# A change to a kernel

A Trainium2 kernel in Tile. Each change is traced through the code before it is run; then its result is given, and at the end why.

## The inputs

From the reference program:

~~~python
kernel_name = 'mk_conv_seq_d2_conv_nchw256_6d8f5b'
~~~

The reference program's inputs, by name, type and shape:

~~~text
x: float32 [4, 256, 64, 64]
L0_conv_wq: float32 [32, 256]
L0_conv_bq: float32 [32]
L0_conv_wk: float32 [32, 256]
L0_conv_bk: float32 [32]
L0_conv_wv: float32 [256, 256]
L0_conv_bv: float32 [256]
L0_conv_gamma: float32 [1]
L1_conv_gn1_w: float32 [256]
L1_conv_gn1_b: float32 [256]
L1_conv_f_w: float32 [96, 256]
L1_conv_f_b: float32 [96]
L1_conv_v_w: float32 [96, 256]
L1_conv_v_b: float32 [96]
L1_conv_proj_w: float32 [256, 96]
L1_conv_proj_b: float32 [256]
L1_conv_sim_alpha: float32 []
L1_conv_sim_beta: float32 []
L1_conv_ls1: float32 [256]
L1_conv_gn2_w: float32 [256]
L1_conv_gn2_b: float32 [256]
L1_conv_mlp_w1: float32 [1024, 256]
L1_conv_mlp_b1: float32 [1024]
L1_conv_mlp_w2: float32 [256, 1024]
L1_conv_mlp_b2: float32 [256]
L1_conv_ls2: float32 [256]
L1_conv_dw_w: float32 [256]
L1_conv_dw_g: float32 [256]
L1_conv_dw_b: float32 [256]
L1_conv_dw_m: float32 [256]
L1_conv_dw_v: float32 [256]
L1_conv_pw_w: float32 [256, 256]
L1_conv_pw_g: float32 [256]
L1_conv_pw_b: float32 [256]
L1_conv_pw_m: float32 [256]
L1_conv_pw_v: float32 [256]
~~~

## The kernel

This version passes the check below. Parts that the changes do not touch are left out, as marked.

~~~python
from contextlib import ExitStack
import concourse.bass as bass
import concourse.tile as tile
from concourse import mybir
from concourse.masks import make_identity
from concourse._compat import with_exitstack
F32 = mybir.dt.float32
F32R = mybir.dt.float32r
AF = mybir.ActivationFunctionType
ALU = mybir.AluOpType
AX = mybir.AxisListType
P = 128
B, C, H, W = 4, 256, 64, 64
N = H * W
KC = C // P
NB = 512
NBLK = N // NB
XT = 1024
D = 32
HEADS, HD = 4, 24
ED = HEADS * HD
HID = 4 * C
GN_EPS = 1e-5
BN_EPS = 1e-3
L2_EPS = 1e-12
RG, GRP = 4, N // NB
LEAD, SLOTS = 11, 10
SEVEN = 7
QW = NB // 2
B21, B11, B12, B22 = range(4)
PAIR = slice(B11, B12 + 1), slice(B21, B22 + 1, 3)
PC = [
    "gn1_w", "gn1_b", "gn2_w", "gn2_b", "ls1", "proj_b", "ls2", "mlp_b2",
    "dw_w", "dw_g", "dw_b", "dw_m", "dw_v", "pw_g", "pw_b", "pw_m", "pw_v",
]
PV = {"b1": 0, "f_b": 8, "bq": 9, "bk": 10, "alpha": 11, "beta": 12, "gamma": 13}
NPV = 14
K_H4, K_H64, K_BD, K_POOL = 0, 4, 68, 164
NK = 676
@with_exitstack
def attention_then_cluster_block(
    ctx: ExitStack,
    tc: tile.TileContext,
    x: bass.AP,
    wqk: bass.AP,
    wv: bass.AP,
    wfv: bass.AP,
    wproj: bass.AP,
    w1: bass.AP,
    w2: bass.AP,
    wpw: bass.AP,
    pc: bass.AP,
    pv: bass.AP,
    bv: bass.AP,
    v_b: bass.AP,
    consts: bass.AP,
    out: bass.AP,
):
    nc = tc.nc
    PSUM = bass.MemoryType.PSUM
    const = ctx.enter_context(tc.tile_pool(name="const", bufs=1))
    big = ctx.enter_context(tc.tile_pool(name="big", bufs=1))
    spool = ctx.enter_context(tc.tile_pool(name="spool", bufs=3 + SLOTS))
    swap = ctx.enter_context(tc.tile_pool(name="swap", bufs=1))
    work = ctx.enter_context(tc.tile_pool(name="work", bufs=2))
    small = ctx.enter_context(tc.tile_pool(name="small", bufs=2))
    ps_s = ctx.enter_context(tc.tile_pool(name="ps_s", bufs=2, space=PSUM))
    ps_a = ctx.enter_context(tc.tile_pool(name="ps_a", bufs=1, space=PSUM))
    ps_m = ctx.enter_context(tc.tile_pool(name="ps_m", bufs=2, space=PSUM))
    dram = ctx.enter_context(tc.tile_pool(name="dram", bufs=2, space=bass.MemoryType.DRAM))
    def everywhere(dst, rows, name):
        d = dram.tile([NB], F32, tag="row", name=f"row_{name}")
        nc.sync.dma_start(out=d.rearrange("(a b) -> a b", b=D), in_=rows)
        nc.sync.dma_start(out=dst, in_=d.partition_broadcast(P))
    def load_x(b, t, dma=nc.sync):
        xb = x[b].rearrange("(k p) h w -> p k (h w)", p=P)
        xt = spool.tile([P, KC, XT], F32, tag="s", name=f"x_{b}_{t}")
        for k in range(KC):
            dma.dma_start(out=xt[:, k, :], in_=xb[:, k, t * XT : (t + 1) * XT])
        return xt
    probe = const.tile([P, 1], F32, name="probe")
    nc.gpsimd.memset(probe, 1.0)
    behind = []
    def loaded(name, ap, shape):
        t = const.tile(shape, F32, name=name)
        behind.append(lambda: nc.sync.dma_start(out=t, in_=ap))
        return t
    xs0 = [load_x(0, 0)]
    wqk_s = const.tile([P, KC, 2, D], F32, name="wqk_s")
    for k in range(KC):
        nc.scalar.dma_start(out=wqk_s[:, k], in_=wqk[k * P : (k + 1) * P, :, :D])
    wv_s = const.tile([P, KC, C], F32, name="wv_s")
    nc.sync.dma_start(out=wv_s, in_=wv.rearrange("(k p) m -> p k m", p=P))
    bqk_s = const.tile([P, 2], F32, name="bqk_s")
# ... lines 95 to 102 left out
    pc_s = const.tile([P, KC, len(PC)], F32, name="pc_s")
    nc.gpsimd.dma_start(out=pc_s, in_=pc.rearrange("(k p) n -> p k n", p=P))
    h64 = loaded("h64", consts[:, K_H64:K_BD], [P, 64])
    pool_w = const.tile([P, 8, 32], F32, name="pool_w")
# ... lines 107 to 114 left out
    def load_mix(b):
        own_w["mix"] = swap.tile([P, KC, 2, 2 * ED + 32], F32, tag="mix", name=f"mix_{b}")
        for f in range(2):
            nc.sync.dma_start(
                out=own_w["mix"][:, :, f, 16 : 16 + 2 * ED],
                in_=wfv.rearrange("(k p) m -> p k m", p=P),
            )
    fvb = const.tile([P, 2 * ED], F32, name="fvb")
    wproj_s = const.tile([ED + 1, C], F32, name="wproj_s")
# ... lines 124 to 140 left out
    ident = const.tile([P, P], F32, name="ident")
    make_identity(nc, ident)
    ones = const.tile([P, P], F32, name="ones")
    nc.gpsimd.memset(ones, 1.0)
    avg = const.tile([P, P], F32, name="avg")
    nc.gpsimd.memset(avg, 1.0 / P)
    left = const.tile([P, P], F32, name="left")
    nc.vector.tensor_tensor(left, ident, avg, ALU.subtract)
    rank = const.tile([P, 4], F32, name="rank")
    for m in range(4):
        nc.gpsimd.memset(rank[:, m : m + 1], 4.0 - m)
    def par(name, k=None):
        i = PC.index(name)
        return pc_s[:, :, i] if k is None else pc_s[:, k, i : i + 1]
    def pvc(name, p=P, off=0):
        i = PV[name] + off
        return pv_s[:p, i : i + 1]
    def rsqrt(dst, src, eps, meanwhile=lambda: None):
        nc.vector.tensor_scalar(dst, src, eps, None, ALU.add)
        nc.scalar.activation(dst, dst, AF.Sqrt)
        meanwhile()
        nc.vector.reciprocal(dst, dst)
    dw_d = const.tile([P, KC], F32, name="dw_d")
    dw_e = const.tile([P, KC], F32, name="dw_e")
    pw_s = const.tile([P, KC], F32, name="pw_s")
    pw_e = const.tile([P, KC], F32, name="pw_e")
    lsb1 = const.tile([P, KC], F32, name="lsb1")
    ab = const.tile([P, 2], F32, name="ab")
    wf_t = const.tile([ED, C], F32, name="wf_t")
    fb_w = pv_s[:ED, PV["f_b"] : PV["f_b"] + 1].to_broadcast([ED, P])
    def load_mlp(b):
        w1_s = own_w["w1"] = swap.tile([P, KC, HID], F32, tag="w1", name=f"w1_{b}")
        w2_s = own_w["w2"] = swap.tile([P, HID // P, C], F32, tag="w2", name=f"w2_{b}")
        nc.sync.dma_start(out=w1_s, in_=w1.rearrange("(k p) m -> p k m", p=P))
        nc.sync.dma_start(out=w2_s, in_=w2.rearrange("(k p) m -> p k m", p=P))
        own_w["q"] = [
            w1_s[:, k, h * HID // 2 : (h + 1) * HID // 2] for k in range(KC) for h in range(2)
        ]
    def turn_mlp():
        _, w_cd, _, w_d = own_w["q"]
        nc.gpsimd.tensor_tensor(w_cd, w_cd, w_d, ALU.add)
        nc.gpsimd.tensor_scalar(w_d, w_d, -1.0, None, ALU.mult)
    def roots():
        for s, v in ((dw_d, "dw_v"), (pw_s, "pw_v")):
            rsqrt(s, par(v), BN_EPS)
        table(AF.Exp)
# ... lines 187 to 200 left out
    def wf():
        tps = ps_m.tile([P, NB], F32, tag="m", name="wf_p")
        for k in range(KC):
            nc.tensor.transpose(
                tps[:ED, k * P : (k + 1) * P], own_w["mix"][:, k, 0, 16 : 16 + ED], ident
            )
        nc.tensor.matmul(tps[:, C : C + ED], fb_w, ident[:ED, :ED], start=True, stop=True)
        nc.scalar.copy(wf_t, tps[:ED, :C])
        nc.scalar.copy(fvb[:, :ED], tps[:, C : C + ED])
    gab = const.tile([P, 2 * KC], F32, name="gab")
    def table(f):
        nc.scalar.activation(probe, probe, f)
    def group_norm(b, which, stats, fill, between=lambda: None, meanwhile=lambda: None):
        nm = f"{which}_{b}"
        mv = small.tile([P, 2], F32, tag="mv", name=f"mv_{nm}")
        nc.vector.bn_aggr(mv, stats.rearrange("p i s -> p (i s)"))
        ps1 = ps_a.tile([P, NB], F32, tag="a0", name=f"gnm_{nm}")
# ... lines 218 to 220 left out
        dv = small.tile([P, 2], F32, tag="dv", name=f"dv_{nm}")
# ... lines 222 to 227 left out
        ps2 = ps_a.tile([P, NB], F32, tag="a1", name=f"gnv_{nm}")
        nc.tensor.matmul(ps2[:, 0:1], avg, mv[:, 1:2], start=True, stop=True)
        rstd = small.tile([P, 1], F32, tag="rstd", name=f"rstd_{nm}")
        rsqrt(rstd, ps2[:, 0:1], GN_EPS, meanwhile)
        fill(3 if which == "gn1" else 2)
        ga = small.tile([P, KC], F32, tag="ga", name=f"ga_{nm}")
        gb = small.tile([P, KC], F32, tag="gb", name=f"gb_{nm}")
# ... lines 235 to 237 left out
    def block(tiles, k, nb):
        o = (nb % 2) * NB
        return tiles[nb // 2][:, k, o : o + NB]
    class Parts:
        pass
    def attention(b, xs, ys):
        own = {}
        stats = small.tile([P, 2 * NBLK, 6], F32, tag="stats", name=f"st1_{b}")
        cells = small.tile([P, KC, NBLK, 4], F32, tag="cells", name=f"cells_{b}")
        qs, ks, slots, mxs, accs, tops, rdens, ts = {}, {}, {}, {}, {}, {}, {}, {}
        def projected(which, i, ps):
            col = 1 if which == "k" else 0
            for k in range(KC):
                for r in range(RG):
                    nc.tensor.matmul(
                        ps[r * D : (r + 1) * D],
                        wqk_s[:, k, col],
                        block(xs, k, 4 * i + r),
                        start=(k == 0),
                        stop=(k == KC - 1),
                    )
        def halves_of(which, i, hi, lo, ps, dma=nc.sync):
            col = 1 if which == "k" else 0
            if which not in own:
                own[which] = dram.tile([NBLK // RG, P, 4, NB], F32, tag=which, name=f"{which}_{b}")
# ... lines 263 to 271 left out
        def stacked(which, nb):
            i, r = divmod(nb, RG)
            return own[which][i, r * D : (r + 1) * D].rearrange("d c n -> (d c) n")
        def staged(name, which, dma=nc.sync):
            st = spool.tile([P, 4, NB], F32R, tag="s", name=f"st_{b}_{name}")
            ps = ps_s.tile([P, 2, NB], F32, tag="s", name=f"pr_{b}_{name}")
            for j, (w, i) in enumerate(which):
                projected(w, i, ps[:, j])
            for j, (w, i) in enumerate(which):
                halves_of(w, i, st[:, 2 * j], st[:, 2 * j + 1], ps[:, j], dma)
        def halved(which, i):
            ps = ps_m.tile([P, NB], F32, tag="m", name=f"{which}p_{b}_{i}")
            two = work.tile([P, 2, NB], F32R, tag="t13", name=f"hl_{which}_{b}_{i}")
            projected(which, i, ps)
            halves_of(which, i, two[:, 0], two[:, 1], ps)
        vps = {}
        def v_half(i):
            if i == 0:
                own["v"] = big.tile([P, N // P, C], F32, tag="v", name=f"v_{b}")
            if i % 2 == 0:
                vps[0] = ps_m.tile([P, 2, C], F32, tag="m", name=f"vp_{b}_{i // 2}")
# ... lines 293 to 303 left out
        def v_pair(i):
            v_half(2 * i)
            v_half(2 * i + 1)
        def q_block(nb):
            qs[nb] = work.tile([P, NB], F32R, tag="q", name=f"q_{b}_{nb}")
            nc.sync.dma_start(out=qs[nb].bitcast(F32), in_=stacked("q", nb))
        def k_unit(u):
            g = u % GRP
            ks[u] = big.tile([P, NB], F32R, tag="k", bufs=2, name=f"k_{b}_{u}")
            nc.sync.dma_start(out=ks[u].bitcast(F32), in_=stacked("k", g))
        def begun(u):
            if u in slots:
                return
            nb, g = divmod(u, GRP)
            if u + 1 < units:
                k_unit(u + 1)
            pool, tag = {SLOTS: (swap, "w1"), SLOTS + 1: (swap, "w2")}.get(
                u % (SLOTS + 2), (spool, "s")
            )
            slots[u] = pool.tile([P, 4, 2, QW], F32, tag=tag, name=f"s_{b}_{u}")
            if g == 0:
                tops[nb] = work.tile([P, 2, NB], F32, tag="top", bufs=1, name=f"top_{b}_{nb}")
        def products(u, h):
            sc = ps_s.tile([P, 2, NB], F32, tag="s", name=f"sc_{b}_{u}_{h}")
            k_s = ks[u]
            for r in range(2):
                nc.tensor.matmul(
                    sc[:, r, :],
                    k_s[:, (2 * h + r) * P : (2 * h + r + 1) * P],
                    qs[u // GRP],
                    start=True,
                    stop=True,
                )
            return sc
        def tiles(t):
            return t.rearrange("p r (h n) -> p r h n", h=2)
        def kept(u, h, sc):
            nc.scalar.copy(slots[u][:, PAIR[h]].rearrange("p h r n -> p r h n"), tiles(sc))
        held, saved = [], {}
        def highest_of(nb, src):
            top = tiles(tops[nb])
            if nb not in saved:
                saved[nb] = src
                return
            nc.vector.tensor_tensor(top, src, top if saved[nb] is None else saved[nb], ALU.max)
            saved[nb] = None
        def caught(n):
            for f in held[:n]:
                f()
            del held[:n]
        def half(u, h, kept_only=False):
            nb, g = divmod(u, GRP)
            if h == 0:
                begun(u)
# ... lines 358 to 366 left out
            return lambda: None
        def score(u, hooks=None, later=None):
            if hooks is None:
                for h in range(2):
                    half(u, h)()
                return
            begun(u)
            nb, g = divmod(u, GRP)
            s, top = slots[u], tops[nb]
            scs = [products(u, h) for h in range(2)]
            kept(u, 0, scs[0])
            hooks.append(lambda: kept(u, 1, scs[1]))
            def tile_of(h, i):
                return s[:, PAIR[h], i]
            def top_of(i):
                return top[:, i].rearrange("p (h n) -> p h n", h=2)
            for h in range(1 if g == 0 else 0, 2):
                for i in range(2):
                    later.append(
                        lambda h=h, i=i: nc.vector.tensor_tensor(
                            top_of(i), tile_of(0, i) if g == 0 else top_of(i), tile_of(h, i), ALU.max
                        )
                    )
        def fold(nb):
            caught(len(held))
            top = tops[nb]
            nc.vector.tensor_tensor(top[:, 0], top[:, 0], top[:, 1], ALU.max)
        def turned_over(nb, tp):
            top = tops.pop(nb)
            for j in range(4):
                nc.tensor.transpose(tp[:, j, :], top[:, 0, j * P : (j + 1) * P], ident)
            return tp
        def across(nb, tag="w2", tp=None):
            if tp is None:
                tp = turned_over(nb, ps_m.tile([P, 4, P], F32, tag="m", name=f"tt_{b}_{nb}"))
            mx = small.tile([P, 4], F32, tag="mx", name=f"mx_{b}_{nb}")
            nc.vector.tensor_reduce(mx, tp, AX.X, ALU.max)
            dg = work.tile([P, 4, P], F32, tag=tag, bufs=1, name=f"dg_{b}_{nb}")
# ... lines 405 to 411 left out
        def spare():
            if "few" not in own:
                own["few"] = swap.tile([P, 7, P], F32, tag="mix", name=f"few_{b}")
                nc.gpsimd.memset(own["few"][:, :3], 0.0)
            return own["few"]
# ... lines 417 to 431 left out
        def rows(one, low, dst, name):
            nc.vector.transpose(low[:D, :D], one)
            everywhere(dst, low[:16, :D], name)
        def highest(nb):
            top = tops.pop(nb)
            low = spare()[:, nb % 2]
            steps = reduced(top[:, 0], top[:, 1], low, ALU.max, nc.scalar.copy)
            next(steps)
            yield
            next(steps)
            yield
            one = next(steps)
            mb = work.tile([P, NB], F32, tag="w2", bufs=1, name=f"mr_{b}_{nb}")
            rows(one, low, mb, f"mx_{b}_{nb}")
            yield mb
        def known(mb):
            nc.scalar.copy(own["hold"][:, 0], mb)
        def spread(nb, dg):
            if nb == 0:
                own["hold"] = ps_s.tile([P, 2, NB], F32, tag="s", name=f"hold_{b}")
            nc.tensor.matmul(
                own["hold"][:, 0], ones, dg.rearrange("p j n -> p (j n)"), start=True, stop=True
            )
        def exps(u, between=lambda: None):
            s = slots[u]
            mb = own["hold"][:, 0].rearrange("p (h n) -> p h n", h=2).unsqueeze(2)
            for j in range(2):
                sh = s[:, PAIR[j]]
                nc.vector.tensor_tensor(sh, sh, mb.to_broadcast([P, 2, 2, QW]), ALU.subtract)
                if j == 0:
                    between()
            if u % GRP < SEVEN:
                b12 = own["hold"][:, 1].rearrange("p (r n) -> p r n", r=2)
                nc.scalar.activation(b12, s[:, B12], AF.Exp)
# ... lines 466 to 469 left out
        def plus(out, x, y, op=ALU.add):
            nc.gpsimd.tensor_tensor(out, x, y, op)
        def factors(u):
            nb, g = divmod(u, GRP)
            s = slots[u]
            if g == 0:
                accs[nb] = work.tile([P, 2, 2, QW], F32, tag="acc", bufs=1, name=f"acc_{b}_{nb}")
            one, both = accs[nb][:, 0], accs[nb][:, 1]
            if g >= SEVEN:
                if g == SEVEN:
                    plus(both, both, one, ALU.subtract)
                for acc, q in ((both, B11), (one, B12), (both, B21), (one, B22)):
                    eng = nc.vector if acc is one and nb == NBLK - 1 else nc.gpsimd
                    eng.tensor_tensor(acc, acc, s[:, q], ALU.add)
                return
            b12 = own["hold"][:, 1].rearrange("p (r n) -> p r n", r=2).unsqueeze(1)
            t31[u] = work.tile([P, 2, 2, QW], F32, tag="t13", name=f"t13_{b}_{u}")
            t4s[u] = work.tile([P, 2, QW], F32, tag="t4", bufs=1, name=f"t4_{b}_{u}")
# ... lines 488 to 497 left out
        def left(g):
            v = own["v"][:, RG * g : RG * (g + 1)].rearrange("p (j r) (h n) -> p j h r n", j=2, h=2)
            return v[:, 0, 0], v[:, 1, 0], v[:, 0, 1], v[:, 1, 1]
        def sums(g):
            if "sums" not in own:
                own["sums"] = [
                    spool.tile([P, GRP, 2, P], F32, tag="s", name=f"sum{j}_{b}") for j in range(3)
# ... lines 505 to 513 left out
        def weigh(u, av, part):
            g, s = u % GRP, slots[u]
            if g >= SEVEN:
                c = part // 2
                for t in (0, 1) if part % 2 == 0 else (2, 3):
                    apart = c == 1 and g == SEVEN and t == 0
                    for h in (slice(0, 1), slice(1, 2)) if apart else (slice(0, 2),):
                        nc.tensor.matmul(
# ... lines 522 to 524 left out
                            start=False,
                            stop=(g == GRP - 1 and t == RG - 1),
                        )
                return
# ... lines 529 to 549 left out
        def gather(nb):
            acc = accs.pop(nb)
            rdens[nb] = work.tile([P, NB], F32, tag="rden", bufs=1, name=f"rden_{b}_{nb}")
            for h in range(2):
                plus(rdens[nb][:, h * QW : (h + 1) * QW], acc[:, 1 - h, 0], acc[:, 1 - h, 1])
        def evict(nb, av, i):
            if i == 0:
                ts[nb] = work.tile([P, 4, QW], F32, tag="t", bufs=1, name=f"t_{b}_{nb}")
            nc.scalar.activation(
                ts[nb][:, (slice(0, 4, 3), slice(1, 3))[i]],
                av[i].rearrange("p (h n) -> p h n", h=2),
                AF.Identity,
                scale=pvc("gamma"),
            )
        def combine(nb, eng):
            t = ts[nb]
            eng.tensor_tensor(t[:, 1], t[:, 1], t[:, 0], ALU.subtract)
            eng.tensor_tensor(t[:, 3], t[:, 1], t[:, 3], ALU.subtract)
            eng.tensor_tensor(t[:, 1], t[:, 1], t[:, 2], ALU.add)
            eng.tensor_tensor(t[:, 2], t[:, 2], t[:, 3], ALU.add)
        def complete(nb, av, c):
            t = ts[nb]
            for dst, src, op in (
                ((t[:, ::3], av[2].rearrange("p (h n) -> p h n", h=2), ALU.add),),
                (
                    (t[:, 1], av[3][:, :QW], ALU.subtract),
                    (t[:, 2], av[3][:, QW:], ALU.add),
                ),
            )[c]:
                nc.vector.scalar_tensor_tensor(dst, src, pvc("gamma"), dst, ALU.mult, op)
# ... lines 580 to 592 left out
        def over(nb):
            rden = rdens[nb].rearrange("p (h n) -> p h n", h=2).unsqueeze(2)
            return rden.to_broadcast([P, 2, 2, QW])
        def leave(nb):
            t = ts[nb].rearrange("p (h k) n -> p h k n", h=2)
            nc.gpsimd.tensor_tensor(t, t, over(nb), ALU.mult)
            if "t" not in own:
                own["t"] = dram.tile([NBLK // 2, P, KC, 2, NB], F32, tag="t", name=f"att_{b}")
        def sent(nb):
            t = ts.pop(nb)
            for k in range(KC):
                nc.sync.dma_start(out=own["t"][nb // 2][:, k, nb % 2], in_=rows_of(t, k))
        def rows_of(t, k):
            return t[:, ::3] if k == 0 else t[:, 1:3]
        def load(i):
            ys.append(load_x(b, i))
        def shift(i):
            for k in range(KC):
                nc.scalar.activation(
                    ys[i][:, k], ys[i][:, k], AF.Identity, bias=gbv[:, k : k + 1]
                )
        def back(i):
            nc.gpsimd.dma_start(
                out=ys[i], in_=own["t"][i].rearrange("p k b n -> p k (b n)"), accum_op=ALU.add
            )
        def back_one(nb):
            nc.gpsimd.dma_start(
                out=block_all(nb), in_=own["t"][nb // 2][:, :, nb % 2], accum_op=ALU.add
            )
        def block_all(nb):
            o = (nb % 2) * NB
            return ys[nb // 2][:, :, o : o + NB]
        def add_one(nb):
            t = ts.pop(nb)
            for k in range(KC):
                y = block(ys, k, nb).rearrange("p (h n) -> p h n", h=2)
                nc.vector.tensor_tensor(y, y, rows_of(t, k), ALU.add)
        def seen(nb, cs=range(KC)):
            for c in cs:
                nc.vector.bn_stats(stats[:, 2 * nb + c, :], block(ys, c, nb))
        def pooled(nb):
            o = (nb % 2) * NB
            nc.vector.tensor_reduce(
                cells[:, :, nb, :],
                ys[nb // 2][:, :, o : o + NB].rearrange("p k (h a w) -> p k a h w", h=8, a=4),
                AX.XY,
                ALU.add,
            )
        units = NBLK * GRP
        dgs, t31, t4s = {}, {}, {}
        def alone():
# ... lines 644 to 652 left out
            for g in range(4):
                for f in sums(g):
                    f()
            for u in range(GRP):
                if u == 0:
                    begun(0)
# ... lines 659 to 663 left out
                if u < 6:
                    v_pair(u + GRP)
                if u > 1:
                    next(rest, None)
# ... lines 668 to 671 left out
            tp = turned_over(0, ps_m.tile([P, 4, P], F32, tag="m", name=f"tt_{b}_0"))
            half(GRP, 0)
            v_pair(14)
            dgs["dg"] = across(0, "w2", tp)
            spread(0, dgs["dg"])
            v_pair(15)
            wf()
            half(GRP, 1)
            exps(0)
            factors(0)
        def maximum():
            dgs["dg"] = across(0, "t")
        def first():
            spread(0, dgs["dg"])
        at = {}
        todo = [(p, h) for p in range(GRP + 1, units) for h in range(2)]
        for u in range(units):
            three = u in (1, 3, 9, 11)
            for part in (0, 1, 3) if three else (0, 2) if u else (1, 3):
                if todo:
                    p, h = todo.pop(0)
                    assert p <= u + LEAD
                    at[u, part] = p, h, three or not u
        assert not todo
        def due(u, part):
            if (u, part) not in at:
                return []
            p, h, kept_only = at[u, part]
            fs = [half(p, h, kept_only)]
            if h and p % GRP == GRP - 1:
                fs.append(lambda: fold(p // GRP))
            return fs
        def weighting(next_x, fill, early, begin):
# ... lines 705 to 723 left out
            for u in range(units):
                nb, g = divmod(u, GRP)
                more = nb + 1 < NBLK
                ripe = more and nb and g == 5
                short = nb == 0 and g == 6
                if g == 0:
                    done, av = av, [
                        pool.tile([P, NB], F32, tag=tag, name=f"av{c}_{b}_{nb}")
# ... lines 732 to 734 left out
                    ]
                maxima = due(u, 0)
                if g == SEVEN:
                    evict(nb, av, 0)
                    evict(nb, av, 1)
                    if nb < NBLK - 2:
                        combine(nb, nc.gpsimd)
                    gather(nb)
                if g + 1 < GRP or more:
                    exps(u + 1)
                if g == SEVEN and nb >= NBLK - 2:
                    combine(nb, nc.vector)
                for f in maxima:
                    f()
                if nb < 2 or g == 6:
# ... lines 750 to 768 left out
                if short:
                    two = ps_s.tile([P, 2, NB], F32, tag="s", name=f"tt_{b}_{nb + 1}")
# ... lines 771 to 774 left out
                if short:
                    dgs["dg"] = across(nb + 1, "w2", tp)
                if g == GRP - 1 and not more:
                    complete(nb, av, 0)
                if u == units - 2:
                    back_one(NBLK - 2)
                maxima = due(u, 2)
                if more and nb and g == GRP - 2:
                    known(mb)
                if g + 1 < GRP or more:
                    factors(u + 1)
                if ripe:
                    next(peak)
                    mb = next(peak)
                for f in maxima:
                    f()
                if (u, 0) not in at or (u, 1) in at:
                    caught(1)
                if u in views:
# ... lines 794 to 805 left out
                weigh(u, av, 3)
                if g == 3 and nb + 2 < NBLK:
                    q_block(nb + 2)
                if g == GRP - 1 and more:
                    complete(nb, av, 0)
                tail(u)
            nb = NBLK - 1
            table(AF.Sqrt)
            two = ps_s.tile([P, 2, NB], F32, tag="s", name=f"den_{b}_{nb}")
# ... lines 815 to 825 left out
            rec = work.tile([P, P], F32, tag="top", bufs=1, name=f"rec_{b}_{nb}")
# ... lines 827 to 846 left out
        parts.factors, parts.sums = factors, [lambda g=g, i=i: sums(g)[i]() for g in range(SEVEN) for i in range(4)]
        parts.score, parts.fold, parts.q_block, parts.k_unit = score, fold, q_block, k_unit
        parts.maximum, parts.first, parts.exps, parts.half = maximum, first, exps, half
        parts.projections = [lambda i=i: v_half(i) for i in range(N // P)]
# ... lines 851 to 855 left out
    def cluster(b, ys, stats, cells, rest, fill, gelu, nxt, maxima, turn):
        pool = small.tile([P, KC, 4, 4], F32, tag="pool", bufs=1, name=f"pool_{b}")
        def pooling():
            rows = cells.rearrange("p k (r two) a -> p k r two a", two=2)
            nc.vector.tensor_tensor(pool, rows[:, :, :, 0], rows[:, :, :, 1], ALU.add)
            nc.vector.tensor_scalar(pool, pool, 1.0 / 256, None, ALU.mult)
        ga, gb = group_norm(b, "gn1", stats, fill, rest, pooling)
        xns, mix = {}, own_w["mix"]
        def norm(nb):
            xns[nb] = xn = work.tile(
                [P, KC, NB], F32, tag=("t", "acc")[nb % 2], bufs=1, name=f"xn1_{b}_{nb}"
            )
            for k in range(KC):
                dst = xn[:, k, :].rearrange("p (f h w) -> p f h w", f=2, h=8)
                src = block(ys, k, nb).rearrange("p (h f w) -> p f h w", h=8, f=2)
                a, s = ga[:, k : k + 1], gb[:, k : k + 1]
                if nb < 2 and k == 0:
                    nc.vector.tensor_scalar(dst, src, a, s, ALU.mult, ALU.add)
                else:
                    nc.scalar.activation(dst, src, AF.Identity, scale=a, bias=s)
# ... lines 876 to 879 left out
        pcen = ps_a.tile([P, NB], F32, tag="a0", name=f"pcen_{b}")
# ... lines 881 to 888 left out
        cen = small.tile([P, 2, 2, 2, 2], F32, tag="cen", bufs=1, name=f"cen_{b}")
# ... lines 890 to 898 left out
        scr = work.tile([P, 2 * NB], F32, tag="top", bufs=1, name=f"scr_{b}")
# ... lines 900 to 914 left out
        wc = ps_a.tile([P, 4, 64], F32, tag="a1", name=f"wc_{b}")
        lens = ps_a.tile([P, NB], F32, tag="a0", name=f"len_{b}")
# ... lines 917 to 931 left out
        dot_b = small.tile([P, 64], F32, tag="dotb", bufs=1, name=f"dotb_{b}")
# ... lines 933 to 935 left out
        vf = [
            spool.tile([P, 2, 4, 2 * ED], F32, tag="s", name=f"vf_{b}_{i}") for i in range(4)
        ]
        prns = [small.tile([P, 64], F32, tag="prn", name=f"prn_{b}_{f}") for f in range(2)]
        sgs = [
            work.tile([P, NB // 2], F32, tag=f"w{f}", bufs=1, name=f"sg_{b}_{f}") for f in range(2)
        ]
        sim = spool.tile([P, 8, 4, 32], F32, tag="s", name=f"sim_{b}")
        nc.gpsimd.memset(sim[:, :, :, 16:], 0.0)
        nc.gpsimd.memset(sim[:, :, :, 16:17], 1.0)
        def folded(t):
            return t.rearrange("p (q j s) -> p q j s", q=2, j=8)
        def quad(t):
            return t.rearrange("p (c m) -> p c m", m=4)
        def over_m(t):
            return t.unsqueeze(2).to_broadcast([P, 64, 4])
        def similar(f):
            sg = sgs[f]
            rsqrt(prns[f], prns[f], L2_EPS, lambda: table(AF.Gelu_apprx_tanh))
            nc.vector.tensor_tensor(quad(sg), quad(sg), over_m(prns[f]), ALU.mult)
            nc.scalar.activation(sg, sg, AF.Tanh, scale=ab[:, 0:1], bias=ab[:, 1:2])
            if f == 0:
                gelu(0)
                table(AF.Sqrt)
        def affine(f):
            nc.vector.tensor_scalar(sgs[f], sgs[f], 0.5, 0.5, ALU.mult, ALU.add)
        def largest(f):
            sg, o, best = sgs[f], oh[:, f * 256 : (f + 1) * 256], bests[f]
            nc.vector.tensor_reduce(best, quad(sg), AX.X, ALU.max)
            nc.vector.tensor_tensor(quad(o), quad(sg), over_m(best), ALU.is_equal)
            nc.vector.tensor_tensor(
                quad(o), quad(o), rank.unsqueeze(1).to_broadcast([P, 64, 4]), ALU.mult
            )
            nc.vector.tensor_reduce(best, quad(o), AX.X, ALU.max)
            nc.vector.tensor_tensor(quad(o), quad(o), over_m(best), ALU.is_equal)
        def weights(f):
            s = sim[:, :, 2 * f : 2 * f + 2, :16].rearrange("p j q s -> p q j s")
            nc.vector.tensor_tensor(
                s, folded(sgs[f]), folded(oh[:, f * 256 : (f + 1) * 256]), ALU.mult
            )
        later = {6: lambda: similar(0)}
        def count(f):
            nc.vector.tensor_reduce(
                bests[0].rearrange("p (q s) -> p q s", q=4)[:, 2 * f : 2 * f + 2],
                folded(oh[:, f * 256 : (f + 1) * 256]).rearrange("p q j s -> p q s j"),
                AX.X,
                ALU.add,
            )
        def heads(nb):
            fh, o = nb // 4, nb % 4
            f = vf[nb // 2][:, nb % 2, :, :ED]
            (nc.gpsimd if nb < NBLK - 1 else nc.vector).tensor_tensor(f, f, f, ALU.mult)
            nc.vector.tensor_reduce(
                prns[fh].rearrange("p (q j h) -> p q j h", q=2, j=8)[:, :, 2 * o : 2 * o + 2],
                f.rearrange("p (g j) (h e) -> p g j h e", g=2, h=HEADS),
                AX.X,
                ALU.add,
            )
        for nb in range(NBLK):
            fh, o = nb // 4, nb % 4
            if 1 < nb + 1 < NBLK:
                norm(nb + 1)
            if nb in later:
                later[nb]()
            xn = xns.pop(nb)
            ps = ps_s.tile([P, 2, 2, C], F32, tag="s", name=f"fv_{b}_{nb}")
            for j in range(4):
# ... lines 1003 to 1028 left out
        agg_p = ps_a.tile([P, NB], F32, tag="a0", name=f"agg_{b}")
        def summed(w, first):
            for j in range(8):
                for q in range(4):
                    nc.tensor.matmul(
                        agg_p[q * 32 : (q + 1) * 32, :ED],
                        w(j, q),
                        vf[2 * (q // 2) + j // 4][:, (j // 2) % 2, 2 * (q % 2) + j % 2, ED:],
                        start=(first and j == 0),
                        stop=(not first and j == 7),
                    )
        fill(4 if nxt else 2)
        heads(NBLK - 1)
        similar(1)
        fill(0 if nxt else 2)
# ... lines 1044 to 1057 left out
        cnt_p = ps_a.tile([P, NB], F32, tag="a1", name=f"cnt_{b}")
# ... lines 1059 to 1063 left out
        sim_t = work.tile([P, 2, NB], F32, tag="t", bufs=1, name=f"simt_{b}")
        def turned(hb):
            tp = ps_s.tile([P, 2, NB], F32, tag="s", name=f"tp_{b}_{hb}")[:, 0, :]
            for j in range(4):
                nc.tensor.transpose(
                    tp[:, j * P : (j + 1) * P],
                    sim[:, 4 * hb + j].rearrange("p q s -> p (q s)"),
                    ident,
                )
            nc.scalar.copy(sim_t[:, hb], tp)
        turned(0)
        aggt = ps_a.tile([P, NB], F32, tag="a1", name=f"aggt_{b}")
# ... lines 1076 to 1085 left out
        gp = ps_a.tile([P, NB], F32, tag="a0", name=f"gp_{b}")
# ... lines 1087 to 1093 left out
        g_s = work.tile([P, C], F32, tag="acc", bufs=1, name=f"g_{b}")
        nc.scalar.copy(g_s, gp[:, :C])
        fill(0 if nxt else 1)
        stats2 = small.tile([P, 2 * NBLK, 6], F32, tag="stats", name=f"st2_{b}")
        pieces = {}
        def seen(hb, c):
            for q in range(4):
                nc.vector.bn_stats(stats2[:, 4 * q + 2 * hb + c, :], pieces[hb, c, q])
        def products(*jobs):
# ... lines 1103 to 1111 left out
            for (hb, c, q), bank in jobs:
                y = pieces[hb, c, q] = ys[2 * (q // 2) + hb][:, c, :].rearrange(
                    "p (h f w) -> p f h w", h=16, f=2
                )[:, q % 2]
                if c == 0:
                    nc.vector.scalar_tensor_tensor(
                        y,
                        bank.rearrange("p (h w) -> p h w", h=16),
                        par("ls1", c),
                        y,
                        ALU.mult,
                        ALU.add,
                    )
                else:
                    add = work.tile(
                        [P, NB], F32, tag=f"w{(4 * hb + q) % 3}", bufs=1, name=f"cl_{b}_{hb}_{q}"
                    )
                    nc.scalar.activation(add, bank, AF.Identity, scale=par("ls1", c))
                    nc.gpsimd.tensor_tensor(
                        y, add.rearrange("p (h w) -> p h w", h=16), y, ALU.add
                    )
        def pair(hb, c, q):
            two = ps_s.tile([P, 2, NB], F32, tag="s", name=f"op_{b}_{hb}_{c}_{q}")
            return [((hb, c, q + i), two[:, i, :]) for i in range(2)]
        def single(hb, c, q):
            return (hb, c, q), ps_a.tile(
                [P, NB], F32, tag=f"a{q % 2}", name=f"op_{b}_{hb}_{c}_{q}"
            )
        products(*pair(0, 0, 0), *pair(0, 0, 2), single(0, 1, 0), single(0, 1, 1))
        seen(0, 0)
        fill(2)
        products(single(0, 1, 2), single(0, 1, 3), *pair(1, 0, 0), *pair(1, 0, 2))
        fill(2)
        products(single(1, 1, 0), single(1, 1, 1), *pair(1, 1, 2))
        seen(0, 1)
        seen(1, 0)
        seen(1, 1)
        if not nxt:
            fill(6)
            return stats2
        nxt.q_block(0)
        nxt.k_unit(0)
        fill(1)
        copies = []
        nxt.score(0, copies, maxima)
        copies.pop()()
        return stats2
    def late_block(b, y, gab):
        nb = NBLK - 1
        ob = out[b].rearrange("(k p) h w -> p k (h w)", p=P)
        held = {}
        def begin():
            held["x"] = spool.tile([P, 2, KC, NB], F32, tag="s", name=f"xl_{b}")
            held["y"] = spool.tile([P, 2, KC, NB], F32, tag="s", name=f"yl_{b}")
            for k in range(KC):
                nc.gpsimd.tensor_copy(held["y"][:, 0, k], y[k])
                nc.scalar.activation(
                    held["x"][:, 0, k],
                    y[k],
                    AF.Identity,
                    scale=gab[:, k : k + 1],
                    bias=gab[:, KC + k : KC + k + 1],
                )
            x = held["x"]
            nc.gpsimd.tensor_tensor(x[:, 1, 0], x[:, 0, 0], x[:, 0, 1], ALU.subtract)
        def hidden(j):
            return held["h", j // 4][:, j % 4]
        def first(j, k):
            if k == 0:
                if j % 4 == 0:
                    held["h", j // 4] = spool.tile([P, 4, NB], F32, tag="s", name=f"hl_{b}_{j}")
                held["p"] = ps_m.tile([P, NB], F32, tag="m", name=f"hlp_{b}_{j}")
            x = held["x"]
            nc.tensor.matmul(
                held["p"],
                own_w["w1"][:, k, j * P : (j + 1) * P],
                x[:, 1, 0] if k and j >= 4 else x[:, 0, k],
                start=(k == 0),
                stop=(k == KC - 1),
            )
            if k:
                nc.scalar.activation(hidden(j), held["p"], AF.Identity, bias=pvc("b1", P, j))
        def gelu(i):
            for j in range(4 * i, 4 * i + 4):
                nc.scalar.activation(hidden(j), hidden(j), AF.Gelu_apprx_tanh)
        def second(j, c):
            if j == 0:
                held["a", c] = ps_m.tile([P, NB], F32, tag="m", name=f"mol_{b}_{c}")
            nc.tensor.matmul(
# ... lines 1201 to 1206 left out
            if j == HID // P - 1:
                t = work.tile([P, NB], F32, tag=f"w{c}", bufs=1, name=f"tl_{b}_{c}")
# ... lines 1209 to 1220 left out
        def last(c, k):
            if k == 0:
                held["p"] = ps_m.tile([P, NB], F32, tag="m", name=f"pwl_{b}_{c}")
# ... lines 1224 to 1246 left out
    def quarters_w2():
        t = own_w["w2"]
        return t[:, :h_n, :P], t[:, h_n:, :P], t[:, :h_n, P:], t[:, h_n:, P:]
    def turn_w2(b, kept):
        a11, _, a21, a22 = quarters_w2()
        w7 = work.tile([P, h_n, P], F32, tag="rden", bufs=1, name=f"w2_7_{b}")
        nc.gpsimd.tensor_tensor(w7, a21, a11, ALU.subtract)
        s1 = work.tile([P, h_n, P], F32, tag="q", name=f"w2_1_{b}") if kept else a21
        nc.gpsimd.tensor_tensor(s1, a21, a22, ALU.subtract)
        s2 = work.tile([P, h_n, P], F32, tag="q", name=f"w2_2_{b}")
        nc.gpsimd.tensor_tensor(s2, s1, a11, ALU.subtract)
        return s1, s2, w7
    def mlp(b, ys, stats2, fill, nxt, blocks, turned, maxima):
        W_A, W_CD, W_B, W_D = own_w["q"]
# ... lines 1261 to 1263 left out
        w_bcd, w_bac, w_abcd = (
            work.tile([P, HID // 2], F32, tag=f"w{i}", bufs=1, name=f"{n}_{b}")
# ... lines 1266 to 1270 left out
        few = swap.tile([P, h_n + 3, P], F32, tag="mix", name=f"w2_3_{b}")
# ... lines 1272 to 1278 left out
        HB = NB // 2
        def norm(nb, eng):
            pairs[nb] = pr = spool.tile([P, 2, KC, NB], F32, tag="s", name=f"xn2_{b}_{nb}")
            def scaled(k):
                nc.vector.tensor_scalar(
                    pr[:, 0, k, :],
                    block(ys, k, nb),
                    ga[:, k : k + 1],
                    gb[:, k : k + 1],
                    ALU.mult,
                    ALU.add,
                )
            def parts():
                rest = factors(eng, pr[:, 0], pr[:, 1])
                scaled(0)
                if nb == 0:
                    next(rest)
                scaled(1)
                yield
                yield from rest
# ... lines 1299 to 1301 left out
        def quarters(t):
            return t[:, 0, :HB], t[:, 0, HB:], t[:, 1, :HB], t[:, 1, HB:]
        def less(zs, eng):
            eng.tensor_tensor(zs[:, 0, 1], zs[:, 1, 0], zs[:, 1, 1], ALU.subtract)
        def last(nb, beside, eng, ready=False):
            zs = pairs.pop(nb)
            if not ready:
                less(zs, eng)
            if beside:
                ps = [
                    ps_m.tile([P, NB], F32, tag="m", name=f"pw{c}_{b}_{nb}") for c in range(KC)
                ]
            else:
                two = ps_s.tile([P, 2, NB], F32, tag="s", name=f"pw_{b}_{nb}")
# ... lines 1316 to 1328 left out
        def rectified(c, o_s, src):
            nc.scalar.activation(
                o_s, src, AF.Relu, scale=pw_s[:, c : c + 1], bias=pw_e[:, c : c + 1]
            )
        def leave(nb, c, o_s):
            nc.sync.dma_start(out=ob[:, c, nb * NB : (nb + 1) * NB], in_=o_s)
        def factors(eng, src, dst):
            e, f, g, h = quarters(src)
            t2, t4, t3, _ = quarters(dst)
            yield eng.tensor_tensor(f, f, e, ALU.subtract)
            yield eng.tensor_tensor(t2, h, f, ALU.subtract)
            yield eng.tensor_tensor(t3, e, t2, ALU.subtract)
            yield eng.tensor_tensor(t4, t2, g, ALU.subtract)
        def left_factors():
            yield nc.gpsimd.tensor_tensor(pw_abcd, pw_q[1], pw_q[0], ALU.subtract)
            yield nc.gpsimd.tensor_tensor(pw_bac, pw_abcd, pw_q[3], ALU.add)
            yield nc.gpsimd.tensor_tensor(pw_bcd, pw_q[2], pw_abcd, ALU.subtract)
        for _ in norm(0, nc.vector):
            pass
        def product(out, w, j, x):
            nc.tensor.matmul(out, w[:, j * P : (j + 1) * P], x, start=True, stop=True)
        def second(nb, acc, hs, j):
            for i, c in ((0, 0), (1, 0), (1, 1), (0, 1)):
                jj = j + h_n * i
                yield nc.tensor.matmul(
                    acc[c],
                    w2_s[:, jj, c * P : (c + 1) * P],
                    hs[:, i],
                    start=(j == 0 and i == c),
                    stop=(j == h_n - 1 and i != c),
                )
# ... lines 1360 to 1363 left out
            def q(bank, half, a, t, start=False, stop=False):
                return nc.tensor.matmul(
                    bank[:, half * HB : (half + 1) * HB], a[:, j], t, start=start, stop=stop
                )
# ... lines 1368 to 1388 left out
        def early(nb, acc):
            yb = block(ys, 0, nb)
            nc.scalar.copy(quarters(pairs[nb][:, 1])[0], acc[1][:, :HB])
            nc.vector.scalar_tensor_tensor(yb, acc[0], par("ls2", 0), yb, ALU.mult, ALU.add)
        def first(nb, j, todo, slots, meanwhile=lambda: None):
            hs = work.tile([P, 2, NB], F32, tag=("t", "acc")[j % 2], bufs=1, name=f"hs_{b}_{nb}_{j}")
            def gelu(i, src):
                nc.scalar.activation(
                    src, src, AF.Gelu_apprx_tanh, bias=pvc("b1", P, j + 4 * (i > 1))
                )
            ws = [
                w[:, j * P : (j + 1) * P] for w in (W_A, w_abcd, W_CD, w_bac, w_bcd, W_B, W_D)
            ]
            seven(f"{nb}_{j}", ws, pairs[nb][:, 0], pairs[nb][:, 1], quarters(hs), gelu, todo, slots, meanwhile)
            return hs
        def pointwise(nb):
            zs = pairs.pop(nb)
            outs, spent = quarters(zs[:, 1]), quarters(zs[:, 0])
            dst = outs[0], spent[0], spent[2], outs[3]
            def done(i, src):
                c = i // 2
                rectified(c, outs[i], src)
                if i % 2 == 0:
                    leave(nb, c, zs[:, 1, c])
            ws = (pw_q[0], pw_abcd, pw_q[1], pw_bac, pw_bcd, pw_q[2], pw_q[3])
            seven(f"{nb}_pw", ws, zs[:, 1], zs[:, 0], dst, done, iter(()), (0,) * 4)
        def seven(n, ws, src, sums, dst, act, todo, slots, meanwhile=lambda: None):
# ... lines 1416 to 1419 left out
            def banks(i):
                return ps_s.tile([P, 2, NB], F32, tag="s", name=f"h{i}_{b}_{n}")
            def plus(dst, ps, term):
                nc.vector.tensor_tensor(dst, ps, term, ALU.add)
                if drips:
                    drips.pop(0)()
            def mo(i):
                for _ in range(slots[i]):
                    next(todo, None)
            def product(out, w, x):
                nc.tensor.matmul(out, w, x, start=True, stop=True)
# ... lines 1431 to 1462 left out
            def relu(c):
                nc.scalar.activation(
                    pairs[nb][:, 1, c, :],
                    block(ys, c, nb),
                    AF.Relu,
                    scale=dw_d[:, c : c + 1],
                    bias=dw_e[:, c : c + 1],
                )
            def scaled(y, term, c):
                nc.vector.scalar_tensor_tensor(y, term, par("ls2", c), y, ALU.mult, ALU.add)
            if len(acc) == KC:
                for c in range(KC):
                    scaled(block(ys, c, nb), acc[c], c)
                    relu(c)
                return
            _, _, z, w = acc
            p7, p5, p6, p4 = (t[:, i * HB : (i + 1) * HB] for t in (z, w) for i in range(2))
            own = pairs[nb][:, 1]
            d1, d2, d3, d4 = quarters(own)
            y0, y1 = block(ys, 0, nb), block(ys, 1, nb)
            nc.vector.tensor_tensor(d4, p6, d1, ALU.add)
            nc.vector.tensor_tensor(d3, p7, d4, ALU.add)
            nc.vector.tensor_tensor(d2, p5, d4, ALU.add)
            scaled(y1[:, HB:], p5, 1)
            scaled(y1[:, :HB], p4, 1)
            drips.append(lambda: scaled(y0, own[:, 0], 0))
            drips.extend([lambda: None] * 3)
            drips.append(
                lambda: scaled(
                    y1.rearrange("p (x n) -> p x n", x=2),
                    d3.unsqueeze(1).to_broadcast([P, 2, HB]),
                    1,
                )
            )
            hooks.append(lambda: relu(0))
            return lambda: relu(1)
        hooks, drips = [], []
        def hook():
            while hooks:
                hooks.pop(0)()
        def rest():
            if maxima:
                maxima.pop(0)()
        acc, todo, slots = None, iter(()), (0,) * 4
        own = ahead = iter(())
        at = {(u, 3): u for u in range(1, 7)} | {(7, 2): 7}
        if blocks < NBLK:
            at |= {(6, 1): 6, (6, 2): 7}
            del at[6, 3]
        for nb in range(blocks):
            end = nb == blocks - 1
            for j in range(4):
                if j > 1:
                    rest()
                if end and j == 3:
                    rest()
                    rest()
                pw = (lambda: last(nb - 1, True, nc.gpsimd)) if end and j == 2 else lambda: None
                hs = first(nb, j, todo, slots, pw)
                if nb == 0 and j == 0:
                    fill(N)
                if j > 1 or end:
                    rest()
                if nxt and nb:
                    for _ in range(2 if j == 0 else 1):
                        if nxt.sums:
                            nxt.sums.pop(0)()
                if j == 0:
                    if nb:
                        rectify = finish(nb - 1, acc)
                    acc = [
                        ps_a.tile([P, NB], F32, tag=f"a{c}", name=f"mo{c}_{b}_{nb}")
                        for c in range(KC)
                    ]
                    if not end:
                        acc += [
                            ps_m.tile([P, NB], F32, tag="m", name=f"mo{c}_{b}_{nb}")
                            for c in range(2, 4)
                        ]
                    elif nxt:
                        nc.sync.dma_start(
                            out=a21_s, in_=w2.rearrange("(k p) m -> p k m", p=P)[:, :h_n, P:]
                        )
                        nxt.q_block(1)
                elif j == 1:
                    assert not drips and not hooks
                    if nb:
                        rectify()
                    if not end:
                        ahead = norm(nb + 1, nc.gpsimd)
                        if nb:
                            own = factors(nc.gpsimd, pairs[nb - 1][:, 1], pairs[nb - 1][:, 0])
                        else:
                            own = left_factors()
                elif j == 2 and nb and not end:
                    pointwise(nb - 1)
                scored = nxt and (nb, j) in at
                if scored:
                    copies = []
                    nxt.score(at[nb, j], copies, maxima)
                    copies.pop()()
                if len(acc) == KC:
                    todo = second(nb, acc, hs, j)
# ... lines 1566 to 1575 left out
        if nxt:
            while maxima:
                rest()
            nxt.fold(0)
# ... lines 1580 to 1583 left out
        if nxt:
            nxt.first()
        finish(blocks - 1, acc)
        if blocks < NBLK:
            y = []
            for k in range(KC):
                y.append(work.tile([P, NB], F32, tag=f"w{k}", bufs=1, name=f"y_{b}_{k}"))
                nc.gpsimd.tensor_copy(y[k], block(ys, k, NBLK - 1))
            nc.gpsimd.tensor_copy(gab[:, :KC], ga)
            nc.gpsimd.tensor_copy(gab[:, KC:], gb)
        if nxt:
            nxt.half(GRP, 0)
            nxt.exps(0, lambda: less(pairs[blocks - 1], nc.vector))
        last(blocks - 1, bool(nxt), nc.vector, bool(nxt))
        if nxt:
            nxt.half(GRP, 1)
            nxt.factors(0)
        if blocks < NBLK:
            return late_block(b, y, gab)
    def filler(todo):
        def fill(n):
            for _ in range(min(n, len(todo))):
                todo.pop(0)()
        return fill
    with tc.manual_schedule():
# ... lines 1609 to 1611 left out
        for b in range(B):
            xs1 = []
            nxt = attention(b + 1, xs1, []) if b + 1 < B else None
            def next_x():
                if nxt:
                    xs1.append(load_x(b + 1, len(xs1)))
# ... lines 1618 to 1627 left out
            def turn():
                if nxt:
                    turn_mlp()
                turned.extend(turn_w2(b, not nxt))
            maxima = []
            stats2 = cluster(b, here.ys, stats, cells, rest, fill, gelu, nxt, maxima, turn)
            late = mlp(b, here.ys, stats2, fill, nxt, NBLK - (b == B - 2), turned, maxima)
            here = nxt
def _laid_out(i):
    import numpy as np
    f = np.float32
    def T(a):
        return np.ascontiguousarray(np.asarray(a).T)
# ... lines 1641 to 1659 left out
    cst[:ED, K_H64 : K_H64 + 64] = np.tile(np.repeat(h4, 4, axis=1), (1, 4))
# ... lines 1661 to 1681 left out
def kernel(**inputs):
# ... lines 1683 to 1686 left out
    for name, a in _laid_out(inputs).items():
        arrays[f"in_{name}"] = a
        args.append(
            nc.dram_tensor(f"in_{name}", a.shape, mybir.dt.from_np(a.dtype), kind="ExternalInput").ap()
        )
    args.append(nc.dram_tensor("out_0", (B, C, H, W), F32, kind="ExternalOutput").ap())
# ... lines 1693 to 1697 left out
~~~

## The check

Each version is built for the chip and then run in the instruction-level simulator with its race detector on. The run must end, and the outputs must be finite and agree with the reference within bounds. A version can fail by a data race, a semaphore race, a deadlock, NaN or inf, wrong values, a read of memory that it has not written, or a refusal by the build. The simulator fills memory that was never written with NaN and refuses most reads of bytes that still belong to an earlier tile. Tile gives a tile its slot at its first write; tiles of one tag take their slots in the order in which the code first writes them, while other ready work may be reordered; a deadlock over slots is found when the kernel is built. The race detector takes semaphore waits and drains, with what follows from them, as order. Queue order serves between TensorE's matmuls and transposes, except in the row-tile case below; on another engine it does not order a compute instruction's write after an earlier compute instruction's read, whatever the distance. It also counts as data races, when nothing orders them, two engines on one PSUM bank and 32-partition quadrant, reads included; two matmuls from different row tiles of one tiling mode into one bank and quadrant; and two Pool instructions in which different Q7 cores both read or both write the same 16 partitions, the cores being counted from each operand's start partition. A wait on an engine's compute instruction covers its earlier compute instructions. Most reads of SBUF or PSUM bytes last written under another tensor's name are refused, padding included.

## Change 1, to the kernel above

~~~diff
--- before.py
+++ after.py
@@ -25,6 +25,7 @@
 L2_EPS = 1e-12
 RG, GRP = 4, N // NB
 LEAD, SLOTS = 11, 10
+EARLY = 3
 SEVEN = 7
 QW = NB // 2
 B21, B11, B12, B22 = range(4)
@@ -1152,9 +1153,10 @@
         nxt.q_block(0)
         nxt.k_unit(0)
         fill(1)
-        copies = []
-        nxt.score(0, copies, maxima)
-        copies.pop()()
+        for u in range(EARLY):
+            copies = []
+            nxt.score(u, copies, maxima)
+            copies.pop()()
         return stats2
     def late_block(b, y, gab):
         nb = NBLK - 1
@@ -1505,7 +1507,7 @@
                 maxima.pop(0)()
         acc, todo, slots = None, iter(()), (0,) * 4
         own = ahead = iter(())
-        at = {(u, 3): u for u in range(1, 7)} | {(7, 2): 7}
+        at = {(2, 3): 3, (3, 3): 4, (5, 3): 5, (6, 3): 6, (7, 2): 7}
         if blocks < NBLK:
             at |= {(6, 1): 6, (6, 2): 7}
             del at[6, 3]
~~~

### Trace

1. The diff.
 - Hunk 1 adds the constant `EARLY = 3`.
 - Hunk 2 scores units 0, 1, 2 of the next image at the end of `cluster`, not only unit 0. It touches spool tag "s" (13 slots), `k` (2 slots), ps_s "s" (2 slots of 2 banks) and the list `maxima`.
 - Hunk 3 makes `at` {(2,3):3, (3,3):4, (5,3):5, (6,3):6, (7,2):7}. The short image still deletes (6,3) and adds (6,1):6, (6,2):7.

2. Is every unit scored once, in order? The loop gives 0, 1, 2. The long table gives 3 to 7. With `blocks` 7 the keys are (2,3), (3,3), (5,3), (6,1), (6,2), giving 3 to 7; `del at[6, 3]` finds its key. Closures: `u` in `hooks.append(lambda: kept(u, 1, scs[1]))` is the parameter of `score`, and `s`, `top` are locals of each call, so the loop does not rebind them. `copies.pop()()` runs at once.

3. Are the keys in DRAM when read? `begun(u)` calls `k_unit(u + 1)`, so the loop loads k 1, 2, 3. `stacked` uses `divmod(nb, RG)` with RG = 4: all have i = 0, the same group as units 0 and 1, which the old code read here. Unit 4 (i = 1) is first asked for by `score(3)` at (2,3), after `fill(N)` at nb 0, j 0. Closed by EARLY stopping at 2.

4. Can the two `k` slots lock? k_2 takes k_0's slot; the readers of k_0 are the products of unit 0, written before `begun(1)`. k_3 waits likewise on unit 1's products. Every wait points backwards in the code.

5. PSUM: each `score` makes two ps_s tiles, both evicted by `kept` before the next score. `hold` is first written in `nxt.first()`, after all of these. Two slots suffice, and the two tiles live at a time sit in different banks.

6. Does spool run out at the end of `cluster`? `ys` holds 4 and the next image's x up to 4. `vf` (4) and `sim` are read by aggregation and `turned`, ahead of the output products. Three score slots make 11, and pairs[0] makes 12. `fill(N)` adds none: `v_half` and `halved` take no spool tile. It fits. Some filler lines and `seven` are left out; no count is drawn from them.

7. Later counts, as slots + ys + pairs + sums, after `fill(N)` has used up x:
 - nb 1, j 2, before `pointwise(0)`: 3+4+3+3 = 13, with pairs 0, 1, 2. `pointwise(0)` at j 2 frees one.
 - nb 2, j 1: `rectify()` precedes `norm(3)`, so ys[0] is finished: 3+3+3+3 = 12. At (2,3), after `pointwise(1)`: 4+3+2+3 = 12.
 - nb 3, j 1: 4+3+3+3 = 13. At (3,3): 5+3+2+3 = 13.
 - nb 4, j 1: ys[1] ends in `rectify()` before `norm(5)`: 5+2+3+3 = 13.
 - nb 5, j 1: 13 again. At (5,3): 6+2+2+3 = 13.
 - nb 6, j 1: 6+1+3+3 = 13. At (6,3): 7+1+2+3 = 13.
 - nb 7, j 2: `last(nb - 1, ...)` pops pairs[6] inside `first`, before unit 7: 8+1+1+3 = 13.
 The short image at (6,1): 7+1+2+3 = 13; at (6,2), after `last` has popped pairs[5]: 8+1+1+3 = 13.
 The skipped entry at nb 4 is what keeps nb 5, j 1 from reaching 14.

8. Does `maxima` keep its order and its data? It starts with 2+4+4 = 10 entries. A normal nb pops four (`rest()` twice at j 2 and at j 3): 6 left after nb 0, 2 after nb 1, then empty before unit 3 appends its four at (2,3). The first two entries write `top` from unit 0; all others fold into it. FIFO order is kept, and `while maxima` drains the remainder before `nxt.fold(0)`. `top` is still first written at nb 0, j 2, after `scr`. Score slots stay live until `exps` and `weigh`, so late maxima read valid data.

9. Operand legality: the added instructions are matmuls with 512 fp32 outputs, one bank each as the Trainium skill's PSUM page requires, plus ScalarE PSUM-to-SBUF copies and sync loads. `wqk_s`, `qs[0]` and w2's parts are not disturbed; the `q` tag sees no new tile.

10. Weighing: no fault was found. The riskiest access is the first write of pairs[5] at nb 4, j 1 with five score slots live; `rectify()` ahead of `norm(nb + 1)` closes it by ending ys[1]. Next is nb 1, j 2, with pairs[2] live, exactly 13. The forecast is that the version passes; the remaining doubt is in left-out lines that might hold another spool tile.

Verdict before the run: it passes the check (chance of passing: 83 in 100).

### Result

The version passed the check. It also gave the right result on a Trainium2 chip.

## Why change 1 passed

A near version deadlocked:

~~~text
DeadlockException: Deadlock detected!
Tile s_1_4_4255 (needed by I-4262, InstTensorCopy from kernel.py::342) is waiting for a slot of tag 's' of pool 'spool' (bufs=13); all of that tag's slots are held by s_1_0_3793, s_1_1_3805, s_1_2_3816, s_1_3_3827, sum0_1_4091, sum1_1_4092, sum2_1_4093, x_0_0_2857, x_0_1_2900, x_0_2_2929, x_0_3_2967, xn2_0_1_3973, xn2_0_2_4144.
Tile hp_0_2_0_4270 (needed by I-4271, InstMatmult from kernel.py::1432) is waiting for a slot of tag 's' of pool 'ps_s' (bufs=2); all of that tag's slots are held by sc_1_4_0_4256, sc_1_4_1_4259.
If the tiles on a line above must be live at the same time, raise bufs= for their tag or give some of them another tag.
[cut]
~~~

From that version to this one:

~~~diff
--- before.py
+++ after.py
@@ -26,5 +26,5 @@
 RG, GRP = 4, N // NB
 LEAD, SLOTS = 11, 10
-EARLY = 4
+EARLY = 3
 SEVEN = 7
 QW = NB // 2
@@ -1508,5 +1508,8 @@
         acc, todo, slots = None, iter(()), (0,) * 4
         own = ahead = iter(())
-        at = {(u - EARLY + 1, 3): u for u in range(EARLY, GRP)}
+        at = {(2, 3): 3, (3, 3): 4, (5, 3): 5, (6, 3): 6, (7, 2): 7}
+        if blocks < NBLK:
+            at |= {(6, 1): 6, (6, 2): 7}
+            del at[6, 3]
         for nb in range(blocks):
             end = nb == blocks - 1
~~~

The version holds because the 13 spool slots of tag "s" are never short at a point where the next release sits behind the requester. The deciding lines are `EARLY = 3` and the first keys of the new `at`, (2,3) and (3,3), with nothing at nb 1.

The near version had `EARLY = 4`, so its `at` put unit 4 at (1,3). There the message lists four score tiles, three sums, `x_0_0` to `x_0_3`, `xn2_0_1` and `xn2_0_2`: 4+3+4+2 = 13. `s_1_4` would be a fourteenth. `x_0_0` and `xn2_0_1` are still needed by block 1's work, which ends at nb 2, in `rectify()` and `pointwise(nb - 1)`. But `hp_0_2_0` of nb 2 needs a ps_s slot, and both are held by `sc_1_4_0` and `sc_1_4_1`, whose ScalarE copies into `s_1_4` cannot start. That closes the cycle.

Now (1,3) asks for nothing, and unit 3 comes at (2,3), after `x_0_0` and `xn2_0_1` have ended: 4+3+2+3 = 12. Later units follow as further blocks end. The rule is the message's: all live tiles of a tag must fit its `bufs`. The near version never became a program, so no chip was involved.

The trace in hindsight. The forecast was right. Step 7 decided it, with the 13-slot count carried through every nb; Its nb 1 row gives the near version's holders once `pointwise(0)` has run: four scores instead of three, plus 4+2+3, fill all 13 before unit 4 asks.

Step 7 places each pairs tile at j 1, though left-out lines drive `ahead`. The near version would count 4+4+3+2 = 13 there, with two of the three sums tiles written, and its message shows `xn2_0_2` with a slot. The feared 14 at nb 5 is not run.

Step 6 also rests partly on left-out filler lines. The pass shows that no slot deadlock arose there, whatever those lines hold.

To carry over. When a change starts producers of a bounded tag earlier, count that tag's live tiles at each request and check that the next release does not sit behind the waiting request, in an engine's written order or through a PSUM slot that it holds.
